# A change to a kernel

A Trainium2 kernel in raw Bass. Each change is traced through the code before it is run; then its result is given, and at the end why.

## The inputs

The reference program's inputs, by name, type and shape:

~~~text
x: float32 [4, 1024, 1024]
fside_BxSxS_0: float32 [4, 1024, 1024]
cond_512: float32 [4, 256]
L0_cond_w: float32 [1024]
L0_cond_u: float32 [1024]
L0_ffn_weight: float32 [1024, 1024]
L0_ffn_bias: float32 [1024]
~~~

## The kernel

This version passes the check below. Parts that the changes do not touch are left out, as marked.

~~~python
from contextlib import ExitStack
import concourse.bass as bass
from concourse import mybir
from concourse.alu_op_type import AluOpType as ALU
P = 128
F32 = mybir.dt.float32
F16 = mybir.dt.float16
BF16 = mybir.dt.bfloat16
ACT = mybir.ActivationFunctionType
AX = mybir.AxisListType
E30 = 10686474581524.463
CAP = 30.0
DEN_MIN = 1e-8
LN_BIAS = 2.0 ** -60
S_MIN = 2.0 ** -40
HI_SCALE = 2.0 ** -2
LO_GAIN = 2.0 ** 7
SIGN = 1.0
TINY = 2.0 ** -126
TINY_GAIN = 2.0 ** 24
SEED = 2
def bi_wkv_binary_ffn(nc, x, k, cond, w, u, weight, bias, out):
    B, T, C = x.shape
    CT = C // P
    TT = T // P
    H = 512
    NH = T // H
    TH = H // P
    N = B * CT
    LAG = CT + 1
    TD = cond.shape[1]
    LAST = N - CT
    NO = 4
    SOON = N - 6
    NX = 3
    NV = 3
    PLAIN = range(TT // 2 + 1, TT)
    assert T == C and NH == 2 and CT == 8 and N == 32
    MORE = {9: 0, 10: 2, 11: 5, 12: 7, 13: 9, 17: 19, 18: 21, 19: 23, 20: 26, 21: 28, 22: 30, 23: 32}
    def made(n):
        return 0 if n < LAG else MORE.get(n, 2 * (n - LAG + 1))
    def cleared(n):
        if n < LAG or n == LAST - 1:
            return made(n)
        return made(n) if made(n) == made(n - 1) else made(n) - 1
    copied = {u - 1: n for n in range(LAST) for u in range(cleared(n - 1), cleared(n))}
    STORED = {11: 22, 12: 23, 13: 24, 14: 24, 15: 25, 16: 26, 17: 26, 18: 27, 19: 28, 20: 28, 21: 29, 22: 29, 23: 30}
    added = []
    for m in range(LAST):
        n = copied[2 * m + 1] + 1 if m not in STORED else STORED[m]
# ... lines 51 to 54 left out
    def summed(n):
        return [m for m in range(LAST) if added[m] == n]
    def hurried(n):
        return 2 <= n < LAST and n % 3 == 1
    def split(n):
        return hurried(n) or 2 <= n <= CT
    def ends(n):
        return range(2 * (n // 3 - 1), 2 * (n // 3)) if n % 3 == 0 and 3 <= n <= LAG else range(0)
    def put_off(n):
        return 0 < n < CT and n % 3 == 0
    def tile_of(a, n):
        return a.rearrange("b (q p) (c f) -> b c p q f", p=P, f=P)[n // CT, n % CT]
    with ExitStack() as ctx:
        def sb(name, shape, dt=F32):
            return ctx.enter_context(nc.sbuf_tensor(name, shape, dt))
        def ps(name, shape, dt=F32):
            return ctx.enter_context(nc.psum_tensor(name, shape, dt))
        def sem(name):
            return ctx.enter_context(nc.semaphore(name))
# ... lines 74 to 82 left out
        y_fm = [sb(f"y_fm{p}", [P, T]) for p in range(2)]
        o_nat = [sb(f"o_nat{p}", [P, TT, P]) for p in range(NO)]
        x_end = sb("x_end", [P, TT - 2, C])
        orow = sb("orow", [P, C])
        y_start = sb("y_start", [P, 2])
        acts = sb("acts", [P, 2, 2 * CT, T], F16)
        sgn = sb("sgn", [P, CT, C], F16)
        w_nat = y_fm
        junk = o_nat[2][:, :, :].rearrange("p q f -> p (q f)")
        park = [acts[:, 0, i, :].bitcast(F32) for i in range(CT)]
        ident = sb("ident", [P, P])
        rows = x_end[0:3 * CT, 0, 0:P]
        wub = sb("wub", [P, 3 * CT])
# ... lines 96 to 111 left out
        oscale = sb("oscale", [P, N])
# ... lines 113 to 119 left out
        sT = ps("sT", [P, T])
        prod = ps("prod", [P, NH, H])
        yT = ps("yT", [P, TH, P])
# ... lines 123 to 125 left out
        wT = prod[:, :, :].rearrange("p h (c f) -> p (h c) f", f=P)
# ... lines 127 to 143 left out
        st = {a: sem("d_" + a) for a in (
            "kT", "below", "expE", "expU", "sig", "sT", "clamp", "val", "own", "Fd", "Fn", "starts", "yd", "yn", "den",
            "ln", "rec", "chk", "two", "inv", "gate", "base", "hi", "hib", "lo",
            "prod", "ev", "yT", "yc", "abs", "sgn", "wT", "xT", "rawT", "orow", "orow_sb", "early", "early_sb", "soon", "nat", "weighed", "joined", "scaled", "whole",
            "res", "prior_hi", "prior_hib", "prior_lo", "last_den", "last_ln", "last_rec", "last_chk", "last_inv", "last_gate",
            "last_base", "last_hi", "last_hib", "last_lo")}
        def seed(eng, *steps):
            for a in steps:
                eng.sem_inc(st[a], SEED)
        def done(eng, a, n):
            eng.wait_ge(st[a], n + 1 + SEED)
        def k_landed(eng, n):
            eng.wait_ge(k_in[n % 2], (n - 1 if n % 2 else n - 2) * 8 + 16)
        def landed(eng, sems, n, p):
            eng.wait_ge(sems[p], (n - p) * 8 + 16)
        def x_landed(eng, n):
            eng.wait_ge(x_in[n % NX], n // NX * 16 + 16)
        def flags(n):
            return dict(wt=int(n < CT), nxt=int(n + 1 < N), nxt3=int(n + 3 < N),
                        mid=int(1 <= n), low=int(2 <= n), late=int(LAG <= n))
        def run(step):
            for n in range(N):
                step(n, n % 2, **flags(n))
        yT_flat = yT[:, :, :].rearrange("p q f -> p (q f)")
        bank = [kT[:, 0:H], kT[:, H:T], prod[:, 0, :], yT_flat, prod[:, 1, :], cols[:, :], sT[:, H:T], sT[:, 0:H]]
        park_bank = [prod[:, 0, :], prod[:, 1, :], sT[:, 0:H], sT[:, H:T], yT_flat, prod[:, 0, :], prod[:, 1, :], sT[:, 0:H]]
        def made_in(u):
            if u == 4 * CT:
                return yT_flat
            return sT[:, u % 2 * H:(u % 2 + 1) * H] if u > 4 * CT and u // 2 % 2 else prod[:, u % 2, :]
        def parked(i):
            return CT - 4 if i < 4 else CT - 3
        def time_half(i):
            return slice(H, T) if i == 0 else slice(0, H)
        def x_of(n):
            return x_end[:, n - SOON, :].rearrange("p (q f) -> p q f", q=TT) if n >= SOON else x_nat[n % NX][:, :, :]
        def x_flat(n):
            return x_end[:, n - SOON, :] if n >= SOON else x_nat[n % NX][:, :, :].rearrange("p q f -> p (q f)")
        def o_tail(j):
            if 3 <= j < TT - 2:
                return x_end[:, j - 3, :]
            if j == TT - 1:
                return x_end[:, 3, :]
            a = x_nat[(j + 2) % NX] if j < 3 else k_nat[0]
            return a[:, :, :].rearrange("p q f -> p (q f)")
        def rows_of(j):
            q = (j + TT // 2) % TT
            return slice(q * P, (q + 1) * P)
        def natural(a, j):
            return a[B - 1, rows_of(j), :]
        block = ctx.enter_context(nc.Block())
        @block.sync
        def _(sp):
            for i, a in enumerate((w, u, bias)):
                sp.dma_start(x_end[i * CT:(i + 1) * CT, 0, 0:P], a.rearrange("(c p) -> c p", p=P)).then_inc(s_par, 16)
            sp.dma_start(cond4, cond).then_inc(s_cond, 16)
            sp.wait_ge(s_par, 48)
            sp.wait_ge(s_cond, 16)
            sp.dma_start(k_nat[1][:, :, :], tile_of(k, 1)).then_inc(k_in[1], 16)
            def load_x(n):
                sp.dma_start(x_nat[n % NX][:, :, :], tile_of(x, n)).then_inc(x_in[n % NX], 16)
            def load_tail(j):
                sp.wait_ge(b_in[j], 16)
                sp.dma_start(o_tail(j), natural(out, j)).then_inc(t_in[j], 16)
            def fill(b, q):
                t = slice(q * P, (q + 1) * P)
                sp.dma_start(out[b, t, :], x[b, t, :]).then_inc(x_out[b], 16)
            def fill_last(j):
                sp.dma_start(natural(out, j), natural(x, j)).then_inc(t_out[j], 16)
            load_x(0)
            load_x(1)
            def step(n, p, wt, nxt, nxt3, mid, low, late):
                if wt:
                    done(sp, "wT", n - 2)
                    done(sp, "abs", n - 2)
                    sp.dma_start(w_nat[p][:, :], weight.rearrange("(o p) i -> o p i", p=P)[n])\
                      .then_inc(w_in[p], 16)
                if n == 0:
                    load_x(2)
                if mid and n + 2 < SOON:
                    done(sp, "sT", n - 1)
                    load_x(n + 2)
                if nxt3:
                    done(sp, "kT", n + 1)
                    sp.dma_start(k_nat[1 - p][:, :, :], tile_of(k, n + 3)).then_inc(k_in[1 - p], 16)
                if 1 <= n < 7:
                    sp.dma_start(x_of(SOON + n - 1), tile_of(x, SOON + n - 1)).then_inc(s_soon[n - 1], 16)
                if n == N - 2:
                    done(sp, "gate", SOON + 2)
                    load_tail(5)
                    done(sp, "kT", N - 2)
                    load_tail(6)
                if n == N - 1:
                    done(sp, "gate", SOON + 3)
                    load_tail(7)
                if 1 <= n <= 3 * TT:
                    fill((n - 1) // TT, (n - 1) % TT)
                if 1 <= n <= TT:
                    fill_last(n - 1)
            run(step)
            for j in PLAIN:
                for h in range(NH):
                    done(sp, "res", 2 * j + h)
                    if j == TT - 1:
                        sp.dma_start(natural(out, j)[:, h * H:(h + 1) * H], o_tail(j)[:, h * H:(h + 1) * H])\
                          .then_inc(s_plain, 16)
                if j < TT - 1:
                    sp.dma_start(natural(out, j), o_tail(j)).then_inc(s_plain, 16)
            sp.wait_ge(s_plain, 16 * len(PLAIN) + 16)
            for p in range(NO):
                sp.wait_ge(o_out[p], 16 * len(range(p, LAST, NO)))
            sp.wait_ge(s_tail, 16 * (TT - len(PLAIN)))
        @block.gpsimd
        def _(pool):
# ... lines 258 to 262 left out
            def low_half(n, p):
                done(pool, "hib", n)
                pool.tensor_tensor(acts[:, 1, n % (2 * CT), :], wkv[p][:, :], rec[p][:, :], ALU.subtract)\
                    .then_inc(st["lo"], 1)
            def low_part(n, p, t):
                done(pool, "hib", n)
                return pool.tensor_tensor(acts[:, 1, n % (2 * CT), t], wkv[p][:, t], rec[p][:, t], ALU.subtract)
            def biases(j):
                pool.wait_ge(t_out[j], 16)
                pool.dma_start(natural(out, j), bias.unsqueeze(0).to_broadcast([P, C]), accum_op=ALU.add)\
                    .then_inc(b_in[j], 16)
            def store(m):
                done(pool, "yc", 2 * m + 1)
                pool.wait_ge(x_out[m // CT], 16 * TT)
                pool.dma_start(tile_of(out, m), o_nat[m % NO][:, :, :], accum_op=ALU.add)\
                    .then_inc(o_out[m % NO], 16)
            def base(n):
                done(pool, "gate", n)
                landed(pool, num_in, n, n % 2)
                pool.tensor_tensor(wkv[n % 2][:, :], wkv[n % 2][:, :], ekv[n % NV], ALU.mult).then_inc(st["base"], 1)
            def step(n, p, wt, nxt, nxt3, mid, low, late):
                W, R = wkv[1 - p][:, :], rec[1 - p][:, :]
                ready = summed(n)
                if low:
                    base(n - 2)
                if n <= LAST:
                    for m in ready[0:1]:
                        store(m)
                    ready = ready[1:]
                if 3 <= n < TT + 3:
                    biases(n - 3)
                if mid:
                    done(pool, "rec", n - 1)
                    done(pool, "lo", n - 3)
                    pool.tensor_tensor(W, euk[1 - p][:, :], R, ALU.mult).then_inc(st["chk"], 1)
                if split(n):
                    low_part(n - 2, p, slice(0, H))
                elif low:
                    low_half(n - 2, p)
                if mid:
                    done(pool, "two", n - 1)
                    pool.tensor_tensor(W, W, R, ALU.mult).then_inc(st["inv"], 1)
                done(pool, "yn", n)
                pool.dma_start(ekv[n % NV], own[p][:, :], accum_op=ALU.add).then_inc(num_in[p], 16)
                if split(n):
                    done(pool, "den", n)
                    low_part(n - 2, p, slice(H, T)).then_inc(st["lo"], 1)
                if n == N - 1:
                    base(n - 1)
                for m in ready:
                    store(m)
            run(step)
            def join(i):
                j, o = TT // 2 + i // 2, slice(i % 2 * H, (i % 2 + 1) * H)
                pool.tensor_tensor(park[i], park[i], orow[:, o], ALU.mult).then_inc(st["weighed"], 1)
                pool.wait_ge(st["weighed"], i - 1)
                pool.wait_ge(t_in[j], 16)
                pool.tensor_tensor(o_tail(j)[:, o], o_tail(j)[:, o], park[i], ALU.add).then_inc(st["joined"], 1)
            pool.wait_ge(st["last_base"], 2)
            pool.wait_ge(st["orow_sb"], 1)
            pool.wait_ge(st["early_sb"], CT)
            def add_tail(j):
                done(pool, "res", 2 * j + 1)
                pool.wait_ge(b_in[j], 16)
                pool.dma_start(natural(out, j), o_tail(j), accum_op=ALU.add).then_inc(s_tail, 16)
            join(2)
            add_tail(0)
            join(3)
            add_tail(1)
            add_tail(2)
            join(4)
            add_tail(3)
            join(5)
            add_tail(4)
            join(6)
            join(7)
        @block.tensor
        def _(pe):
            seed(pe, "kT", "sT", "prod", "yT", "wT")
            def turn(dst, src, what, one):
                for q in range(src):
                    ins = pe.transpose(dst(q), what(q), one)
                return ins
            def k_turn(n, p):
                k_landed(pe, n)
                done(pe, "own", n - 1)
                turn(lambda q: kT[:, q * P:(q + 1) * P], TT, lambda q: k_nat[p][:, q, :],
                     ident[:, :]).then_inc(st["kT"], 1)
            def x_turn(i):
                pe.wait_ge(s_soon[i], 16)
                pe.wait_ge(st["soon"], i)
                turn(lambda q: x_turned[:, q * P:(q + 1) * P], TT, lambda q: x_of(SOON + i)[:, q, :],
                     ident[:, :]).then_inc(st["xT"], 1)
            def s_turn(n):
                done(pe, "sig", n if n < LAST - 1 else SOON - 1)
                done(pe, "gate", n - 1)
                turn(lambda q: sT[:, q * P:(q + 1) * P], TT, lambda q: x_of(n)[:, q, :],
                     ident[:, :]).then_inc(st["sT"], 1)
            def raw_turn(n):
                x_landed(pe, n)
                done(pe, "gate", LAST - 2)
                done(pe, "sig", n - 1)
                turn(lambda q: sT[:, q * P:(q + 1) * P], TT, lambda q: x_of(n)[:, q, :],
                     ident[:, :]).then_inc(st["rawT"], 1)
            def product(u, tiles):
                m, h = u // 2, u % 2
                for c in tiles:
                    for part, view in enumerate((sgn[:, :, :], sgn[:, :, :].bitcast(BF16))):
                        ins = pe.matmul(made_in(u), view[:, c, m % CT * P:m % CT * P + P],
                                        acts[:, part, m // CT % 2 * CT + c, h * H:(h + 1) * H],
                                        start=(part == 0 and c == 0), stop=(part == 1 and c == CT - 1))
                return ins
            def part(u, lo, hi):
                done(pe, "lo", u // (2 * CT) * CT + hi - 1)
                product(u, range(lo, hi))
            def rest(u):
                done(pe, "lo", u // (2 * CT) * CT + CT - 1)
                product(u, range(CT - 1, CT)).then_inc(st["prod"], 1)
            def unit(u):
                done(pe, "lo", u // (2 * CT) * CT + CT - 1)
                done(pe, "ev", u - 2 if u < 4 * CT else u - 4)
                product(u, range(CT)).then_inc(st["prod"], 1)
            def turned(u):
                if 0 <= u < 2 * LAST:
                    done(pe, "ev", u)
                    done(pe, "yc", u - 1)
                    turn(lambda q: yT[:, q, :], TH,
                         lambda q: y_fm[u // 2 % 2][:, u % 2 * H + q * P:u % 2 * H + (q + 1) * P],
                         ident[:, :]).then_inc(st["yT"], 1)
            def begun(i, lo, hi):
                done(pe, "lo", LAST + hi - 1)
                ins = across(TT + i, park_bank[i], range(lo, hi), lo == 0, hi == parked(i))
                if hi == parked(i):
                    ins.then_inc(st["early"], 1)
            def across(v, dst, tiles, begin, end):
                for c in tiles:
                    for part, view in enumerate((sgn[:, :, :], sgn[:, :, :].bitcast(BF16))):
                        ins = pe.matmul(dst, acts[:, part, LAST // CT % 2 * CT + c, rows_of(v // 2)],
                                        view[:, c, v % 2 * H:(v % 2 + 1) * H],
                                        start=(begin and part == 0 and c == tiles[0]),
                                        stop=(end and part == 1 and c == tiles[-1]))
                return ins
            pe.wait_ge(s_id, 2)
            pe.wait_ge(s_par, 48)
            pe.transpose(wub_ps, rows, ident[0:3 * CT, 0:3 * CT]).then_inc(s_rows, 1)
            pe.wait_ge(s_csum, 1)
            pe.matmul(csum_ps, csum[:, 0:1].to_broadcast([B, P]), ident[0:B, 0:B], start=True, stop=True)\
              .then_inc(s_every, 1)
            for i in range(NH):
                pe.wait_ge(k_first[i], 16)
                for q in range(i * TH, (i + 1) * TH):
                    ins = pe.transpose(kT[:, q * P:(q + 1) * P], k_nat[0][:, q, :], ident[:, :])
                ins.then_inc(s_head if i == 0 else st["kT"], 1)
            def step(n, p, wt, nxt, nxt3, mid, low, late):
                if n == LAST:
                    turned(4 * CT - 1)
                    raw_turn(LAST)
                    k_turn(n + 1, 1 - p)
                    part(4 * CT + 1, 0, CT - 2)
                    raw_turn(LAST + 1)
# ... lines 423 to 469 left out
                if n == LAST + 5:
# ... lines 471 to 479 left out
                    for i in range(4):
                        begun(i, 3, 4)
                    turned(47)
                    done(pe, "yc", 47)
                    begun(4, 0, 4)
                if n == LAST + 6:
                    k_turn(n + 1, 1 - p)
                    for i in (5, 6, 7):
                        pe.wait_ge(st["early_sb"], i - 4)
                        begun(i, 0, 4)
                    for i in range(4, CT):
                        begun(i, 4, 5)
                if n >= LAST:
                    return
                units = list(range(made(n - 1), made(n)))
                first = n % CT == 1 and n > LAG
# ... lines 496 to 502 left out
                elif units:
                    if n == LAG + 1:
                        pe.wait_ge(st["soon"], N - SOON)
                    unit(units[0])
                if first:
# ... lines 508 to 522 left out
                if wt:
                    landed(pe, w_in, n, p)
                    done(pe, "sgn", n - 1)
                    if ends(n):
                        pe.wait_ge(st["soon"], ends(n)[-1] + 1)
                    turn(lambda c: wT[:, c, :], CT, lambda c: w_nat[p][:, c * P:(c + 1) * P],
                         ident[:, :]).then_inc(st["wT"], 1)
                if not wt and not late:
                    done(pe, "sgn", CT - 1)
                    pe.wait_ge(s_osc, 1)
                    turn(lambda c: prod[:, c // TH, c % TH * P:(c % TH + 1) * P], CT,
                         lambda c: oscale[:, LAST + c:LAST + c + 1].to_broadcast([P, P]),
                         ident[:, :]).then_inc(st["orow"], 1)
                    pe.wait_ge(st["orow_sb"], 1)
            run(step)
            for v, copies in ((6, 4), (3, 5), (2, 6), (4, 7), (7, 8)):
                pe.wait_ge(st["early_sb"], copies)
                across(v, bank[v], range(CT - 3), True, False)
            done(pe, "own", N - 1)
            for v in (0, 1):
                across(v, bank[v], range(CT - 3), True, False)
            done(pe, "lo", N - 3)
            for v in (0, 1, 2, 3, 4, 6, 7):
                across(v, bank[v], range(CT - 3, CT - 2), False, False)
            done(pe, "yd", N - 1)
            across(5, bank[5], range(CT - 2), True, False)
            def ended(v, lo):
                across(v, bank[v % TT], range(lo, CT), v >= TT, True).then_inc(st["nat"], 1)
            pe.wait_ge(st["prior_lo"], 1)
            pe.wait_ge(st["last_lo"], 1)
# ... lines 553 to 557 left out
            pe.wait_ge(st["last_lo"], 2)
            for v in range(TT, 2 * TT):
                done(pe, "res", v - TT)
                ended(v, parked(v - TT))
        @block.scalar
        def _(act):
            seed(act, "below", "expE", "expU", "sig", "ln", "rec", "two", "hi", "hib", "ev", "yc", "abs", "sgn")
# ... lines 565 to 570 left out
            act.wait_ge(s_ew, 1)
            act.activation(eew[:, :], ew[:, :], ACT.Exp, scale=-1.0).then_inc(s_eew, 1)
            act.wait_ge(s_every, 1)
            act.activation(ecs[:, :], csum_ps, ACT.Exp, scale=-1.0).then_inc(s_ecs, 1)
            def exps(n, p):
                done(act, "kT", n)
                done(act, "den", n - 2)
                act.activation(ek[p], kT[:, :], ACT.Relu, scale=-1.0, bias=cap[:, 0:1]).then_inc(st["below"], 1)
                act.wait_ge(s_capped, 1)
                done(act, "below", n - 1)
                act.activation(ek[p], ek[p], ACT.Exp, scale=-1.0, bias=capped[:, n:n + 1]).then_inc(st["expE"], 1)
                act.activation(euk[p][:, :], kT[:, :], ACT.Exp, bias=ucol[:, n:n + 1])\
                   .then_inc(st["expU"], 1)
            def evac(u):
                m, h = u // 2, u % 2
                act.wait_ge(s_osc, 1)
                done(act, "prod", u)
                if u >= 4:
                    done(act, "yT", u - 4)
                act.activation(y_fm[m % 2][:, h * H:(h + 1) * H], made_in(u), ACT.Identity,
                               scale=oscale[:, m:m + 1], bias=bcol[:, m:m + 1]).then_inc(st["ev"], 1)
            def pair(u):
                m = u // 2
                done(act, "prod", u + 1)
                done(act, "yT", u - 3)
                act.activation(y_fm[m % 2][:, :], sT[:, :] if m % 2 else x_turned, ACT.Identity,
                               scale=oscale[:, m:m + 1], bias=bcol[:, m:m + 1]).then_inc(st["ev"], 2)
            def y_copy(u):
                m, h = u // 2, u % 2
                if h == 0 and m >= NO:
                    act.wait_ge(o_out[m % NO], m // NO * 16)
                done(act, "yT", u)
                act.copy(o_nat[m % NO][:, h * TH:(h + 1) * TH, :], yT[:, :, :]).then_inc(st["yc"], 1)
            def clear(lo, hi):
                for u in range(lo, hi):
                    evac(u)
                    if u >= 1:
                        y_copy(u - 1)
            def inverse(n, p):
                done(act, "den", n)
                done(act, "lo", n - 2)
                act.activation(rec[p][:, :], euk[p][:, :], ACT.Ln, bias=lnb[:, 0:1]).then_inc(st["ln"], 1)
                done(act, "ln", n)
                act.activation(rec[p][:, :], rec[p][:, :], ACT.Exp, scale=-1.0).then_inc(st["rec"], 1)
            def halves(n, p):
                if n >= 2 * CT:
                    done(act, "prod", n // CT * 2 * CT - 2 * CT - 1)
                high = acts[:, 0, n % (2 * CT), :]
                act.mul(high, wkv[p][:, :], 1.0 / LO_GAIN).then_inc(st["hi"], 1)
                done(act, "hi", n)
                act.mul(rec[p][:, :], high, LO_GAIN).then_inc(st["hib"], 1)
            def signs(n, p):
                landed(act, w_in, n, p)
                done(act, "abs", n - 1)
                act.activation(junk, w_nat[p][:, :], ACT.Abs, accum_out=asum[:, n:n + 1])\
                   .then_inc(st["abs"], 1)
                done(act, "wT", n)
                act.activation(sgn[:, :, n * P:(n + 1) * P], wT, ACT.Sign, scale=TINY_GAIN, bias=tiny[:, 0:1])\
                   .then_inc(st["sgn"], 1)
            def end_gate(i):
                act.wait_ge(st["xT"], i + 1)
                act.activation(x_end[:, i, :], x_turned, ACT.Sigmoid).then_inc(st["soon"], 1)
            def raw_gate(n):
                act.wait_ge(st["rawT"], n - LAST + 1)
                act.activation(x_flat(n), sT[:, :], ACT.Sigmoid).then_inc(st["sig"], 1)
            def early_out(i):
                act.wait_ge(st["early"], i + 1)
                act.copy(park[i], park_bank[i]).then_inc(st["early_sb"], 1)
            act.wait_ge(s_const, 3)
            act.wait_ge(s_ucol, 2)
            act.wait_ge(s_head, 1)
# ... lines 642 to 648 left out
            act.wait_ge(s_lscl, 1)
            act.activation(iscl[:, :], lscl[:, :], ACT.Exp, scale=-1.0).then_inc(s_lscl, 1)
            def step(n, p, wt, nxt, nxt3, mid, low, late):
                if mid:
                    inverse(n - 1, 1 - p)
                if n == LAST + 2:
                    y_copy(34)
                    pair(36)
                if n == LAST + 3:
# ... lines 658 to 661 left out
                    y_copy(44)
                    pair(46)
                if n == LAST + 6:
                    early_out(1)
                    early_out(2)
                hasty = hurried(n)
                if hasty:
                    done(act, "base", n - 2)
# ... lines 670 to 676 left out
                    done(act, "base", n - 2)
                    halves(n - 2, p)
                if n == LAST:
                    y_copy(4 * CT - 1)
                    raw_gate(LAST)
                if mid:
                    done(act, "chk", n - 1)
                    act.activation(wkv[1 - p][:, :], wkv[1 - p][:, :], ACT.Copy,
                                   scale=-HI_SCALE * LO_GAIN, bias=2.0 * HI_SCALE * LO_GAIN).then_inc(st["two"], 1)
                if not wt and not late:
                    done(act, "abs", CT - 1)
                    act.wait_ge(s_gain, 1)
                    for b in range(B):
                        ins = act.activation(oscale[:, b * CT:(b + 1) * CT], asum[:, :], ACT.Identity,
                                             scale=gain[:, b:b + 1])
                    ins.then_inc(s_osc, 1)
                if n == LAST:
                    raw_gate(LAST + 1)
                    act.preload_act_table_set("natural_log_exp_and_others")
                if late and hasty:
                    clear(cleared(n - 1), sooner)
# ... lines 698 to 702 left out
                if n == LAST + 5:
                    y_copy(45)
                if n == LAST + 6:
                    early_out(3)
                if nxt:
                    exps(n + 1, 1 - p)
                if n == LAST + 1:
# ... lines 710 to 725 left out
                if n == LAST + 5:
                    y_copy(46)
                    y_copy(47)
                    early_out(0)
                if n == LAST + 6:
                    for i in range(4, CT):
                        early_out(i)
                if late and n < LAST:
                    later = max(sooner, min(cleared(n), made(n - 1) + 1))
                    clear(sooner, later)
# ... lines 736 to 748 left out
                if not wt and not late:
                    act.wait_ge(st["orow"], 1)
                    act.copy(orow[:, 0:H], prod[:, 0, :])
                    act.copy(orow[:, H:C], prod[:, 1, :]).then_inc(st["orow_sb"], 1)
                if late and n < LAST:
                    clear(later, cleared(n))
            run(step)
            def last_inverse(i):
                t = time_half(i)
                act.wait_ge(st["last_den"], i + 1)
                act.activation(rec[1][:, t], euk[1][:, t], ACT.Ln, bias=lnb[:, 0:1]).then_inc(st["last_ln"], 1)
                act.wait_ge(st["last_ln"], i + 1)
                act.activation(rec[1][:, t], rec[1][:, t], ACT.Exp, scale=-1.0).then_inc(st["last_rec"], 1)
            def last_halves(i):
                t = time_half(i)
                high = acts[:, 0, (N - 1) % (2 * CT), t]
                act.wait_ge(st["last_base"], i + 1)
                act.mul(high, wkv[1][:, t], 1.0 / LO_GAIN).then_inc(st["last_hi"], 1)
                act.wait_ge(st["last_hi"], i + 1)
                act.mul(rec[1][:, t], high, LO_GAIN).then_inc(st["last_hib"], 1)
            def prior_halves(i):
                t = time_half(i)
                high = acts[:, 0, (N - 2) % (2 * CT), t]
                done(act, "base", N - 2)
                act.mul(high, wkv[0][:, t], 1.0 / LO_GAIN).then_inc(st["prior_hi"], 1)
                act.wait_ge(st["prior_hi"], i + 1)
                act.mul(rec[0][:, t], high, LO_GAIN).then_inc(st["prior_hib"], 1)
# ... lines 776 to 783 left out
        def _(dve):
            seed(dve, "clamp", "val", "own", "Fd", "Fn", "starts", "yd", "yn", "den", "gate", "res")
            c = [0]
            def link(ins):
                c[0] += 1
                ins.then_inc(s_dve, 1)
                dve.wait_ge(s_dve, c[0])
            def per_batch(col):
                return col.unsqueeze(1).to_broadcast([P, B, CT])
# ... lines 793 to 817 left out
            def shares():
                link(dve.tensor_tensor(back_ps, back[:, :], dec[:, :], ALU.mult))
                dve.tensor_scalar(gain[:, :], tf[:, :], 0.2 / HI_SCALE / (C * SIGN), 0.8 / HI_SCALE / (C * SIGN),
                                  ALU.mult, ALU.add).then_inc(s_gain, 1)
            def caps():
                dve.wait_ge(s_lscl, 2)
                link(dve.tensor_tensor(iscl[:, :], iscl[:, :], scl[:, :], ALU.mult))
                dve.scalar_tensor_tensor(capped[:, :], iscl[:, :], CAP - 1.0, lscl[:, :], ALU.add, ALU.add)\
                   .then_inc(s_capped, 1)
            def forward(buf, n, kind):
                d = dec_ps[:, n:n + 1].to_broadcast([P, T])
                dve.tensor_tensor_scan(buf, d, buf, 0.0, ALU.mult, ALU.add).then_inc(st["F" + kind], 1)
            def starts(n, p):
                done(dve, "Fd", n)
                done(dve, "Fn", n)
                dve.tensor_tensor(y_start[:, :].unsqueeze(2), terms[:, p:3 + n % NV:2 + n % NV - p, T - 1:T],
                                  back_ps[:, n:n + 1].unsqueeze(1).to_broadcast([P, 2, 1]), ALU.mult)\
                   .then_inc(st["starts"], 1)
            def backward(buf, n, kind):
                d = dec_ps[:, n:n + 1].to_broadcast([P, T])
                i = 0 if kind == "d" else 1
                done(dve, "starts", n)
                dve.tensor_tensor_scan(buf[:, ::-1], d, buf[:, ::-1], y_start[:, i:i + 1], ALU.mult, ALU.add)\
                   .then_inc(st["y" + kind], 1)
            def step(n, p, wt, nxt, nxt3, mid, low, late):
                m = n - LAG
                E, V, U, W = ek[p], ekv[n % NV], euk[p][:, :], wkv[1 - p][:, :]
                done(dve, "expE", n)
                if n == 0:
                    dve.tensor_scalar(E, E, E30, scl[:, 0:1], ALU.min, ALU.mult).then_inc(st["clamp"], 1)
                    shares()
                    done(dve, "clamp", 0)
                done(dve, "base", n - NV)
                done(dve, "expU", n)
                dve.tensor_tensor(V, E, kT[:, :], ALU.mult).then_inc(st["val"], 1)
                if low:
                    landed(dve, num_in, n - 2, p)
                dve.scalar_tensor_tensor(own[p][:, :], U, E30, kT[:, :], ALU.min, ALU.mult)\
                   .then_inc(st["own"], 1)
                if n == 0:
                    caps()
                forward(E, n, "d")
                done(dve, "val", n)
                forward(V, n, "n")
                starts(n, p)
                def gate():
                    done(dve, "inv", n - 1)
                    if n <= LAST:
                        done(dve, "sT", n - 1)
                    elif n <= SOON:
                        done(dve, "sig", n - 1)
                    else:
                        dve.wait_ge(st["soon"], n - SOON)
                    S = sT[:, :] if n <= LAST else x_flat(n - 1)
                    dve.scalar_tensor_tensor(W, W, HI_SCALE * LO_GAIN / DEN_MIN, S, ALU.min, ALU.mult)\
                       .then_inc(st["gate"], 1)
                backward(V, n, "n")
                if n == N - 1:
                    gate()
                backward(E, n, "d")
                done(dve, "yd", n)
                if n < N - 1:
                    dve.scalar_tensor_tensor(U, U, E30, E, ALU.min, ALU.add).then_inc(st["den"], 1)
                    if mid:
                        gate()
            run(step)
            S = HI_SCALE * LO_GAIN
            def last_den(i):
                t = time_half(i)
                dve.scalar_tensor_tensor(euk[1][:, t], euk[1][:, t], E30, ek[1][:, t], ALU.min, ALU.add)\
                   .then_inc(st["last_den"], 1)
            def last_refine(i):
                t = time_half(i)
                W, R = wkv[1][:, t], rec[1][:, t]
                dve.wait_ge(st["last_rec"], i + 1)
                dve.scalar_tensor_tensor(W, euk[1][:, t], -S, R, ALU.mult, ALU.mult).then_inc(st["last_chk"], 1)
                dve.wait_ge(st["last_chk"], i + 1)
                dve.scalar_tensor_tensor(W, W, 2.0 * S, R, ALU.add, ALU.mult).then_inc(st["last_inv"], 1)
            def last_gate(i):
                t = time_half(i)
                W = wkv[1][:, t]
                dve.wait_ge(st["last_inv"], i + 1)
                dve.wait_ge(st["soon"], N - SOON)
                dve.scalar_tensor_tensor(W, W, S / DEN_MIN, x_end[:, N - 1 - SOON, t], ALU.min, ALU.mult)\
                   .then_inc(st["last_gate"], 1)
                dve.wait_ge(st["last_gate"], i + 1)
                landed(dve, num_in, N - 1, 1)
                dve.tensor_tensor(W, W, ekv[(N - 1) % NV][:, t], ALU.mult).then_inc(st["last_base"], 1)
            def prior_lo(i):
                t = time_half(i)
                dve.wait_ge(st["prior_hib"], i + 1)
                dve.tensor_tensor(acts[:, 1, (N - 2) % (2 * CT), t], wkv[0][:, t], rec[0][:, t], ALU.subtract)\
                   .then_inc(st["prior_lo"], 1)
            def last_lo(i):
                t = time_half(i)
                dve.wait_ge(st["last_hib"], i + 1)
                dve.tensor_tensor(acts[:, 1, (N - 1) % (2 * CT), t], wkv[1][:, t], rec[1][:, t], ALU.subtract)\
                   .then_inc(st["last_lo"], 1)
# ... lines 916 to 923 left out
            for v in range(2 * TT):
                o = slice(v % 2 * H, (v % 2 + 1) * H)
                dve.wait_ge(st["nat"], v + 1)
                dve.wait_ge(st["orow_sb"], 1)
                if v // 2 in PLAIN:
                    dve.tensor_tensor(bank[v % TT], bank[v % TT], orow[:, o], ALU.mult).then_inc(st["scaled"], 1)
                    dve.wait_ge(st["scaled"], v - 2 * PLAIN[0] + 1)
                    dve.wait_ge(st["joined"], v - 2 * PLAIN[0] + 1)
                    dve.tensor_tensor(o_tail(v // 2)[:, o], bank[v % TT], o_tail(v // 2)[:, o], ALU.add)\
                       .then_inc(st["res"], 1)
                    continue
                if v >= TT:
                    dve.wait_ge(st["early_sb"], CT)
                    dve.tensor_tensor(bank[v % TT], bank[v % TT], park[v - TT], ALU.add).then_inc(st["whole"], 1)
                    dve.wait_ge(st["whole"], v - TT + 1)
                dve.tensor_tensor(o_tail(v // 2)[:, o], bank[v % TT], orow[:, o], ALU.mult).then_inc(st["res"], 1)
                if v == 1:
                    prior_lo(1)
                    last_lo(1)
_INS = ["x", "fside_BxSxS_0", "cond_512", "L0_cond_w", "L0_cond_u", "L0_ffn_weight", "L0_ffn_bias"]
_OUTS = [((4, 1024, 1024), "float32")]
def kernel(**inputs):
# ... lines 946 to 951 left out
    for name in _INS:
        a = _np.ascontiguousarray(inputs[name])
        arrays[f"in_{name}_dram"] = a
        args.append(nc.dram_tensor(f"in_{name}_dram", a.shape, _mybir.dt.from_np(a.dtype), kind="ExternalInput").ap())
    for i, (shape, dtype) in enumerate(_OUTS):
        dt = _mybir.dt.from_np(_np.dtype(dtype))
        args.append(nc.dram_tensor(f"out_{i}_dram", shape, dt, kind="ExternalOutput").ap())
# ... lines 959 to 962 left out
~~~

## The check

Each version is built for the chip and then run in the instruction-level simulator with its race detector on. The run must end, and the outputs must be finite and agree with the reference within bounds. A version can fail by a data race, a semaphore race, a deadlock, NaN or inf, wrong values, a read of memory that it has not written, or a refusal by the build. The simulator fills memory that was never written with NaN and refuses most reads of bytes that still belong to an earlier tile.

## Change 1, to the kernel above

~~~diff
--- before.py
+++ after.py
@@ -34,17 +34,17 @@
     SOON = N - 6
     NX = 3
     NV = 3
-    PLAIN = range(TT // 2 + 1, TT)
+    PLAIN = range(TT // 2, TT)
     assert T == C and NH == 2 and CT == 8 and N == 32
     MORE = {9: 0, 10: 2, 11: 5, 12: 7, 13: 9, 17: 19, 18: 21, 19: 23, 20: 26, 21: 28, 22: 30, 23: 32}
     def made(n):
         return 0 if n < LAG else MORE.get(n, 2 * (n - LAG + 1))
     def cleared(n):
-        if n < LAG or n == LAST - 1:
-            return made(n)
+        if n < LAG:
+            return 0
         return made(n) if made(n) == made(n - 1) else made(n) - 1
-    copied = {u - 1: n for n in range(LAST) for u in range(cleared(n - 1), cleared(n))}
-    STORED = {11: 22, 12: 23, 13: 24, 14: 24, 15: 25, 16: 26, 17: 26, 18: 27, 19: 28, 20: 28, 21: 29, 22: 29, 23: 30}
+    copied = {u - 1: n for n in range(LAST - 1) for u in range(cleared(n - 1), cleared(n))}
+    STORED = {11: 23, 12: 24, 13: 24, 14: 25, 15: 25, 16: 26, 17: 26, 18: 27, 19: 28, 20: 28, 21: 29, 22: 29, 23: 30}
     added = []
     for m in range(LAST):
         n = copied[2 * m + 1] + 1 if m not in STORED else STORED[m]
@@ -89,7 +89,8 @@
         sgn = sb("sgn", [P, CT, C], F16)
         w_nat = y_fm
         junk = o_nat[2][:, :, :].rearrange("p q f -> p (q f)")
-        park = [acts[:, 0, i, :].bitcast(F32) for i in range(CT)]
+        park = [acts[:, 0, 2 * q:2 * q + 2, :].rearrange("p i t -> p (i t)").bitcast(F32) for q in range(TH)]
+        parks = acts[:, 0, 0:CT, :].rearrange("p i t -> p (i t)").bitcast(F32).rearrange("p (q c) -> p q c", q=TH)
         ident = sb("ident", [P, P])
         rows = x_end[0:3 * CT, 0, 0:P]
         wub = sb("wub", [P, 3 * CT])
@@ -144,7 +145,7 @@
         st = {a: sem("d_" + a) for a in (
             "kT", "below", "expE", "expU", "sig", "sT", "clamp", "val", "own", "Fd", "Fn", "starts", "yd", "yn", "den",
             "ln", "rec", "chk", "two", "inv", "gate", "base", "hi", "hib", "lo",
-            "prod", "ev", "yT", "yc", "abs", "sgn", "wT", "xT", "rawT", "orow", "orow_sb", "early", "early_sb", "soon", "nat", "weighed", "joined", "scaled", "whole",
+            "prod", "ev", "yT", "yc", "abs", "sgn", "wT", "xT", "rawT", "orow", "orow_sb", "early", "early_ev", "early_yT", "early_sb", "soon", "nat", "joined", "scaled",
             "res", "prior_hi", "prior_hib", "prior_lo", "last_den", "last_ln", "last_rec", "last_chk", "last_inv", "last_gate",
             "last_base", "last_hi", "last_hib", "last_lo")}
         def seed(eng, *steps):
@@ -166,13 +167,13 @@
                 step(n, n % 2, **flags(n))
         yT_flat = yT[:, :, :].rearrange("p q f -> p (q f)")
         bank = [kT[:, 0:H], kT[:, H:T], prod[:, 0, :], yT_flat, prod[:, 1, :], cols[:, :], sT[:, H:T], sT[:, 0:H]]
-        park_bank = [prod[:, 0, :], prod[:, 1, :], sT[:, 0:H], sT[:, H:T], yT_flat, prod[:, 0, :], prod[:, 1, :], sT[:, 0:H]]
+        park_bank = 2 * [prod[:, 0, :], prod[:, 1, :], sT[:, 0:H], sT[:, H:T]]
         def made_in(u):
             if u == 4 * CT:
                 return yT_flat
             return sT[:, u % 2 * H:(u % 2 + 1) * H] if u > 4 * CT and u // 2 % 2 else prod[:, u % 2, :]
         def parked(i):
-            return CT - 4 if i < 4 else CT - 3
+            return CT - 4 + i // TH
         def time_half(i):
             return slice(H, T) if i == 0 else slice(0, H)
         def x_of(n):
@@ -228,6 +229,9 @@
                     sp.dma_start(k_nat[1 - p][:, :, :], tile_of(k, n + 3)).then_inc(k_in[1 - p], 16)
                 if 1 <= n < 7:
                     sp.dma_start(x_of(SOON + n - 1), tile_of(x, SOON + n - 1)).then_inc(s_soon[n - 1], 16)
+                if n == N - 3:
+                    done(sp, "gate", SOON + 1)
+                    load_tail(4)
                 if n == N - 2:
                     done(sp, "gate", SOON + 2)
                     load_tail(5)
@@ -312,28 +316,20 @@
                 for m in ready:
                     store(m)
             run(step)
-            def join(i):
-                j, o = TT // 2 + i // 2, slice(i % 2 * H, (i % 2 + 1) * H)
-                pool.tensor_tensor(park[i], park[i], orow[:, o], ALU.mult).then_inc(st["weighed"], 1)
-                pool.wait_ge(st["weighed"], i - 1)
+            def join(j):
                 pool.wait_ge(t_in[j], 16)
-                pool.tensor_tensor(o_tail(j)[:, o], o_tail(j)[:, o], park[i], ALU.add).then_inc(st["joined"], 1)
-            pool.wait_ge(st["last_base"], 2)
-            pool.wait_ge(st["orow_sb"], 1)
-            pool.wait_ge(st["early_sb"], CT)
+                pool.tensor_tensor(o_tail(j), o_tail(j), park[j - PLAIN[0]], ALU.add).then_inc(st["joined"], 1)
             def add_tail(j):
                 done(pool, "res", 2 * j + 1)
                 pool.wait_ge(b_in[j], 16)
                 pool.dma_start(natural(out, j), o_tail(j), accum_op=ALU.add).then_inc(s_tail, 16)
-            join(2)
             add_tail(0)
-            join(3)
+            pool.wait_ge(st["early_sb"], CT)
+            join(4)
             add_tail(1)
+            join(5)
             add_tail(2)
-            join(4)
             add_tail(3)
-            join(5)
-            add_tail(4)
             join(6)
             join(7)
         @block.tensor
@@ -391,9 +387,20 @@
                          ident[:, :]).then_inc(st["yT"], 1)
             def begun(i, lo, hi):
                 done(pe, "lo", LAST + hi - 1)
-                ins = across(TT + i, park_bank[i], range(lo, hi), lo == 0, hi == parked(i))
+                for c in range(lo, hi):
+                    for part, view in enumerate((sgn[:, :, :], sgn[:, :, :].bitcast(BF16))):
+                        ins = pe.matmul(park_bank[i], view[:, c, i * P:i * P + P],
+                                        acts[:, part, LAST // CT % 2 * CT + c, 0:H],
+                                        start=(part == 0 and c == 0), stop=(part == 1 and c == parked(i) - 1))
                 if hi == parked(i):
                     ins.then_inc(st["early"], 1)
+            def early_turn(i):
+                pe.wait_ge(st["early_ev"], i + 1)
+                done(pe, "yc", 47)
+                pe.wait_ge(st["early_sb"], i)
+                turn(lambda q: yT[:, q, :], TH,
+                     lambda q: y_fm[i // 2 % 2][:, i % 2 * H + q * P:i % 2 * H + (q + 1) * P],
+                     ident[:, :]).then_inc(st["early_yT"], 1)
             def across(v, dst, tiles, begin, end):
                 for c in tiles:
                     for part, view in enumerate((sgn[:, :, :], sgn[:, :, :].bitcast(BF16))):
@@ -415,8 +422,8 @@
                 ins.then_inc(s_head if i == 0 else st["kT"], 1)
             def step(n, p, wt, nxt, nxt3, mid, low, late):
                 if n == LAST:
+                    raw_turn(LAST)
                     turned(4 * CT - 1)
-                    raw_turn(LAST)
                     k_turn(n + 1, 1 - p)
                     part(4 * CT + 1, 0, CT - 2)
                     raw_turn(LAST + 1)
@@ -480,15 +487,22 @@
                     for i in range(4):
                         begun(i, 3, 4)
                     turned(47)
-                    done(pe, "yc", 47)
+                if n == LAST + 6:
+                    pe.wait_ge(st["early_ev"], 1)
                     begun(4, 0, 4)
-                if n == LAST + 6:
+                    early_turn(0)
+                    pe.wait_ge(st["early_ev"], 2)
+                    begun(5, 0, 4)
                     k_turn(n + 1, 1 - p)
-                    for i in (5, 6, 7):
-                        pe.wait_ge(st["early_sb"], i - 4)
-                        begun(i, 0, 4)
+                    early_turn(1)
+                    pe.wait_ge(st["early_ev"], 3)
+                    begun(6, 0, 4)
+                    early_turn(2)
+                    pe.wait_ge(st["early_ev"], 4)
+                    begun(7, 0, 4)
                     for i in range(4, CT):
                         begun(i, 4, 5)
+                    early_turn(3)
                 if n >= LAST:
                     return
                 units = list(range(made(n - 1), made(n)))
@@ -535,17 +549,33 @@
                          ident[:, :]).then_inc(st["orow"], 1)
                     pe.wait_ge(st["orow_sb"], 1)
             run(step)
-            for v, copies in ((6, 4), (3, 5), (2, 6), (4, 7), (7, 8)):
-                pe.wait_ge(st["early_sb"], copies)
-                across(v, bank[v], range(CT - 3), True, False)
+            def opened(v, hi):
+                across(v, bank[v], range(hi), True, False)
+            def sixth(*results):
+                done(pe, "lo", N - 3)
+                for v in results:
+                    across(v, bank[v], range(CT - 3, CT - 2), False, False)
+            pe.wait_ge(st["early_ev"], 5)
+            opened(2, CT - 3)
+            early_turn(4)
+            pe.wait_ge(st["early_ev"], 6)
+            opened(4, CT - 3)
+            pe.wait_ge(st["early_ev"], 7)
+            opened(7, CT - 3)
+            early_turn(5)
+            pe.wait_ge(st["early_ev"], 8)
+            opened(6, CT - 3)
             done(pe, "own", N - 1)
-            for v in (0, 1):
-                across(v, bank[v], range(CT - 3), True, False)
-            done(pe, "lo", N - 3)
-            for v in (0, 1, 2, 3, 4, 6, 7):
-                across(v, bank[v], range(CT - 3, CT - 2), False, False)
+            opened(0, CT - 3)
+            opened(1, CT - 3)
+            early_turn(6)
+            sixth(0, 1, 2)
+            early_turn(7)
+            sixth(4, 6, 7)
+            pe.wait_ge(st["early_sb"], CT)
+            opened(3, CT - 2)
             done(pe, "yd", N - 1)
-            across(5, bank[5], range(CT - 2), True, False)
+            opened(5, CT - 2)
             def ended(v, lo):
                 across(v, bank[v % TT], range(lo, CT), v >= TT, True).then_inc(st["nat"], 1)
             pe.wait_ge(st["prior_lo"], 1)
@@ -558,7 +588,7 @@
             pe.wait_ge(st["last_lo"], 2)
             for v in range(TT, 2 * TT):
                 done(pe, "res", v - TT)
-                ended(v, parked(v - TT))
+                ended(v, parked(v % 2 * TH))
         @block.scalar
         def _(act):
             seed(act, "below", "expE", "expU", "sig", "ln", "rec", "two", "hi", "hib", "ev", "yc", "abs", "sgn")
@@ -633,9 +663,17 @@
             def raw_gate(n):
                 act.wait_ge(st["rawT"], n - LAST + 1)
                 act.activation(x_flat(n), sT[:, :], ACT.Sigmoid).then_inc(st["sig"], 1)
-            def early_out(i):
+            def early_evac(i):
                 act.wait_ge(st["early"], i + 1)
-                act.copy(park[i], park_bank[i]).then_inc(st["early_sb"], 1)
+                if i >= 4:
+                    act.wait_ge(st["early_yT"], i - 3)
+                else:
+                    done(act, "yT", 44 + i)
+                act.activation(y_fm[i // 2 % 2][:, i % 2 * H:(i % 2 + 1) * H], park_bank[i], ACT.Identity,
+                               scale=oscale[:, LAST + i:LAST + i + 1]).then_inc(st["early_ev"], 1)
+            def early_copy(i):
+                act.wait_ge(st["early_yT"], i + 1)
+                act.copy(parks[:, :, i * P:(i + 1) * P], yT[:, :, :]).then_inc(st["early_sb"], 1)
             act.wait_ge(s_const, 3)
             act.wait_ge(s_ucol, 2)
             act.wait_ge(s_head, 1)
@@ -651,6 +689,8 @@
             def step(n, p, wt, nxt, nxt3, mid, low, late):
                 if mid:
                     inverse(n - 1, 1 - p)
+                if n == LAST:
+                    y_copy(30)
                 if n == LAST + 2:
                     y_copy(34)
                     pair(36)
@@ -662,8 +702,12 @@
                     y_copy(44)
                     pair(46)
                 if n == LAST + 6:
-                    early_out(1)
-                    early_out(2)
+                    early_evac(1)
+                    early_copy(0)
+                    early_evac(2)
+                if n == LAST + 7:
+                    early_evac(7)
+                    early_copy(4)
                 hasty = hurried(n)
                 if hasty:
                     done(act, "base", n - 2)
@@ -677,7 +721,6 @@
                     done(act, "base", n - 2)
                     halves(n - 2, p)
                 if n == LAST:
-                    y_copy(4 * CT - 1)
                     raw_gate(LAST)
                 if mid:
                     done(act, "chk", n - 1)
@@ -691,6 +734,7 @@
                                              scale=gain[:, b:b + 1])
                     ins.then_inc(s_osc, 1)
                 if n == LAST:
+                    y_copy(4 * CT - 1)
                     raw_gate(LAST + 1)
                     act.preload_act_table_set("natural_log_exp_and_others")
                 if late and hasty:
@@ -703,7 +747,12 @@
                 if n == LAST + 5:
                     y_copy(45)
                 if n == LAST + 6:
-                    early_out(3)
+                    early_copy(1)
+                    early_evac(3)
+                if n == LAST + 7:
+                    early_copy(5)
+                    early_copy(6)
+                    early_copy(7)
                 if nxt:
                     exps(n + 1, 1 - p)
                 if n == LAST + 1:
@@ -726,10 +775,13 @@
                 if n == LAST + 5:
                     y_copy(46)
                     y_copy(47)
-                    early_out(0)
+                    early_evac(0)
                 if n == LAST + 6:
-                    for i in range(4, CT):
-                        early_out(i)
+                    early_copy(2)
+                    early_evac(4)
+                    early_evac(5)
+                    early_copy(3)
+                    early_evac(6)
                 if late and n < LAST:
                     later = max(sooner, min(cleared(n), made(n - 1) + 1))
                     clear(sooner, later)
@@ -752,6 +804,8 @@
                     act.copy(orow[:, H:C], prod[:, 1, :]).then_inc(st["orow_sb"], 1)
                 if late and n < LAST:
                     clear(later, cleared(n))
+                if n == LAST - 1:
+                    evac(4 * CT - 1)
             run(step)
             def last_inverse(i):
                 t = time_half(i)
@@ -927,15 +981,10 @@
                 dve.wait_ge(st["orow_sb"], 1)
                 if v // 2 in PLAIN:
                     dve.tensor_tensor(bank[v % TT], bank[v % TT], orow[:, o], ALU.mult).then_inc(st["scaled"], 1)
-                    dve.wait_ge(st["scaled"], v - 2 * PLAIN[0] + 1)
-                    dve.wait_ge(st["joined"], v - 2 * PLAIN[0] + 1)
-                    dve.tensor_tensor(o_tail(v // 2)[:, o], bank[v % TT], o_tail(v // 2)[:, o], ALU.add)\
-                       .then_inc(st["res"], 1)
+                    dve.wait_ge(st["scaled"], v - TT + 1)
+                    dve.wait_ge(st["joined"], v // 2 - PLAIN[0] + 1)
+                    dve.tensor_tensor(o_tail(v // 2)[:, o], bank[v % TT], o_tail(v // 2)[:, o], ALU.add)                       .then_inc(st["res"], 1)
                     continue
-                if v >= TT:
-                    dve.wait_ge(st["early_sb"], CT)
-                    dve.tensor_tensor(bank[v % TT], bank[v % TT], park[v - TT], ALU.add).then_inc(st["whole"], 1)
-                    dve.wait_ge(st["whole"], v - TT + 1)
                 dve.tensor_tensor(o_tail(v // 2)[:, o], bank[v % TT], orow[:, o], ALU.mult).then_inc(st["res"], 1)
                 if v == 1:
                     prior_lo(1)
~~~

### Trace

1. The diff in order.
 - `PLAIN` gains tile 4. `cleared(23)` goes from 32 to 31; `copied` covers n up to 22. `STORED` moves stores 11, 12 and 14 one step later.
 - `park` becomes four [P,1024] fp32 views of `acts[:,0,0:8]`, and `parks` covers all of them.
 - Semaphores `weighed` and `whole` go; `early_ev` and `early_yT` arrive.
 - `park_bank` becomes prod0, prod1, sT0, sT1, twice. `parked(i)` is 4 for i<4, else 5.
 - SP loads tail 4 at n=29.
 - Pool `join` is per tile and unscaled. Its opening waits go, and `add_tail(4)` goes.
 - PE: `begun` uses the product orientation, `early_turn` is new, steps 24, 29 and 30 are reordered, and the tail is rebuilt.
 - ACT: `early_evac` and `early_copy` replace `early_out`; `evac(31)`, `y_copy(30)` and `y_copy(31)` move.
 - DVE: the park add goes, and the indices are rebased.

2. Do writer and reader of the park agree? `acts[:,0,0:8,:]` holds 8*1024 fp16 = 4096 fp32 per partition. `parks[:, q, i*P:(i+1)*P]` is fp32 q*1024+i*128. `park[q]` takes slots 2q and 2q+1, fp32 q*1024 to q*1024+1023. `begun(i)` gives features i*128.. for times 0:512; turned, `yT[:,q,:]` is time q*128+p. `join(j)` reads `park[j-4]`, and `rows_of(4)` is q=0, `rows_of(7)` is q=3. The layouts agree.

3. Is the scaling applied once? `early_evac` scales by `oscale[:, LAST+i]` per feature partition, as `evac` does. The DVE scales only the bank by `orow`. Bias comes through `biases`. Tiles: v=8 (features 0:512) calls `ended(8, parked(0)=4)`, and `begun` 0..3 held tiles 0..3; v=9 calls `parked(4)=5`, and `begun` 4..7 held 0..4. Every tile is counted once. The new start flag is c==0, the stop flag c==parked-1, so `begun(4,0,4)` then `begun(4,4,5)` is one group.

4. Who still uses acts slots 0..7? Batch 2 products (units 32..47) read them. The ACT queue passes `pair(46)`, which waits `done("prod",47)`, before `early_copy(0)`. Batch 3 uses slots 8..15. Closed.

5. Reuse of `y_fm`. `early_evac(0..3)` overwrite the halves of units 44..47 and wait `done("yT",44+i)`. `early_evac(4)` waits `early_yT>=1`, its half having been read by `early_turn(0)`; `early_evac(7)` waits for 4, which is `early_turn(3)`. Closed by those waits.

6. PSUM banks. `begun(4)` on prod0 follows `early_ev>=1`, `begun(5)` on prod1 follows 2, `begun(6)` on sT0 follows 3, `begun(7)` on sT1 follows 4. In the tail, `opened(2)` on prod0 follows 5, `opened(4)` on prod1 follows 6, `opened(7)` on sT0 follows 7, `opened(6)` on sT1 follows 8. These match evacs 4, 5, 6, 7. `yT`: `early_turn(i)` waits `early_sb>=i`, and turn 0 has `yc` 47; `opened(3)` takes it after `early_sb>=8`. `opened(0)` and `opened(1)` on kT follow own(31). No two engines meet in a bank.

7. Deadlock at steps 29 to 31. ACT 29 ends in evac(0). ACT 30: inverse(29), evac1, copy0, evac2, halves(28), two(29), copy1, evac3, exps(31), copy2, evac4, evac5, copy3, evac6. PE 30: ev1, begun4, turn0, ev2, begun5, k_turn(31), turn1, ev3, begun6, turn2, ev4, begun7, finishing tiles, turn3. copy0 needs turn0, which needs ev1 and yc 47: available. copy1 needs turn1, after k_turn(31), which needs own(30), fed by ACT 29. exps(31) needs that k_turn, already issued. turn2 needs copy1; ev4 needs evac3, which does not need turn2. evac4 needs early 5, hence lo(28), from Pool 30 and halves(28), earlier on ACT. turn3 needs copy2. No cycle.

8. PE tail against ACT 31: evac7 needs early 8 and turn3. copy4 needs turn4, after opened(2). halves(29) precedes copy5; turn5 needs ev 6 and copy4. turn6 comes after own(31), fed by ACT 30. `sixth` needs lo(29), from Pool 31 after halves(29). copy6 then lets turn7 go, then copy7. Counts reach 8 each. Tile 5 for v=3 comes in `opened(3, 6)` after `sixth` has waited lo(29); v=5 opens six tiles too.

9. Pool tail. Removed waits: `last_base` 2, `orow_sb`, `weighed`, and the early position of `early_sb`. Pool no longer reads `orow`; `early_sb>=8` precedes `join(4)`. Does `last_base` protect anything join writes? `o_tail(4)` is x_end 1, 5 is x_end 2, 7 is x_end 3, 6 is k_nat[0], while last_gate reads x_end 5. Nothing overlaps. Order is add0 (res of v=1), join4, add1, join5, add2, add3 (res of v=7), join6, join7. DVE v=8 needs joined 1, v=10 needs 2, v=12 needs 3: none precedes its cause.

10. Tail 4: `load_tail(4)` waits gate(27), the last reader of x_end 1, and `b_in[4]`. The join waits `t_in[4]`. SP stores tile 4 after res 9. `s_plain` reaches 3 + 2 = 5 increments, 80 = 16*4+16. `s_tail` reaches 64 = 16*(8-4). The `t_in` allocation is not printed; indices 5..7 already exist.

11. Steps 23 and 24. cleared(22)=29, cleared(23)=31: ACT clears 29 and 30, then `evac(31)` (prod 31, yT 27), then y_copy(30) in 24. y_copy(30) needs turned(30) on PE (partly left out: kernel, step); the printed `units` come from `made`, not `cleared`. PE 24: raw_turn(24), turned(31), k_turn, part(33), raw_turn(25). ACT 24: y_copy(30), raw_gate(24), y_copy(31), raw_gate(25). turned(31) has ev 31 and yc 30, and part(33) on prod1 still follows it. Orders match.

12. A possible loss: sig(24) used to imply yc 31, because y_copy(31) came before raw_gate(24). Unit 32 goes into `yT_flat`. Its own wait is left out; sig(25), needed by `s_turn(23)`, still implies yc 31.

13. Stores. `copied` has indices up to 27, and m<=10 needs at most 21. y_copy(30) needs `o_out[3]>=48`, with store(11) in Pool 23, earlier. Store 12 is the early one of Pool 24 and precedes y_copy(32), whose place is not printed. Store 13 ends Pool 24, before y_copy(34) in 26. Store 14 in 25 precedes y_copy(36), since pair(36) is in 26. No cycle is visible.

14. Operands: Identity and copy from PSUM on ScalarE and Pool adds on SBUF only are legal, since the Trainium skill (PSUM page) lets ScalarE read PSUM and bars GpSimd and DMA there. The number of `st` names is unchanged. No fault was found in the printed lines. The riskiest access is `early_turn` and `early_copy` sharing `yT`, closed by `pe.wait_ge(st["early_sb"], i)`; the residue is unit 32's unseen wait. The forecast is a pass.

Verdict before the run: it passes the check (chance of passing: 80 in 100).

### Result

The version passed the check.

## Why change 1 passed

A near version deadlocked:

~~~text
DeadlockException: Deadlock detected!
simulate(): machine quiescent with 9 timeline(s) still parked — deadlock:
  Core 0: ACT waits for PE, PE waits for ACT.
  Core 0: ACT is stuck at I-3837 (TensorCopy, kernel.py:633): d_yT (Sem192) is 33 and must be >= 34. PE I-2214 (Matmult, kernel.py:340) would add 1, but comes 4 instructions after I-2210, where PE is stuck; 16 more instructions would add to it.
  Core 0: PE is stuck at I-2210 (EventSemaphore, just before kernel.py:340): d_ev (Sem191) is 33 and must be >= 34. ACT I-3870 (Activation, kernel.py:620) would add 1, but comes 21 instructions after I-3837, where ACT is stuck; 8 more instructions would add to it.
[cut]
~~~

From that version to this one:

~~~diff
--- before.py
+++ after.py
@@ -805,4 +805,6 @@
                 if late and n < LAST:
                     clear(later, cleared(n))
+                if n == LAST - 1:
+                    evac(4 * CT - 1)
             run(step)
             def last_inverse(i):
~~~

The change lowers `cleared(23)` from 32 to 31, so the `clear` calls of step 23 stop after `evac(30)`. They no longer evacuate unit 31. In step 24 the PE issues `turned(4 * CT - 1)`, whose `done(pe, "ev", u)` needs `d_ev` >= 31 + 1 + 2 = 34. ACT issues `y_copy(4 * CT - 1)`, which needs `d_yT` >= 34, the increment of that same turn. One line keeps the ring open: `evac(4 * CT - 1)` under `if n == LAST - 1:`, at the end of ACT's step 23 and ahead of both. Its own waits, `s_osc`, prod 31 and yT 27, do not depend on unit 31's turn.

The near version lacks only that line. Its message shows 2 seeds plus 31 evacuations, `d_ev` 33 of 34, with PE at I-2210. ACT stands at I-3837 with `d_yT` 33 of 34. The next evacuation, I-3870 (likely unit 32), is 21 instructions behind ACT's stop. ACT's queue is strict FIFO by the Trainium skill (its PSUM page), so it cannot be reached.

The kernel before the change had no such gap: its `cleared` returned `made(n)` at `n == LAST - 1`, so `clear` included `evac(31)`. The deciding rule comes from the code's counts: an in-order engine must issue an increment before a wait of its own that depends on it. The message confirms it.

On a chip. No chip run of this version is shown, and a pass in the simulator leaves that open.

The trace in hindsight. The forecast was right. Step 11 decided it: ACT clears 29 and 30, then `evac(31)`, ahead of `turned(31)` and of `y_copy(31)` in step 24. Step 14 named the shared `yT` as the riskiest access, while the near run shows that the added `evac` line carries a certain deadlock when absent. Steps 11, 12 and 13 touched left-out lines: where unit 30 is turned, unit 32's own wait, and where `y_copy(32)` stands. Step 10 left the `t_in` allocation open. The pass settles these doubts for the simulator's check only.

To carry over. When a change shortens a range that issues evacuations on an in-order engine, list the units that drop out and find where each is now issued. It must come before that engine's own wait on a result that the other engine makes from that unit.
